# A change to a kernel

A Trainium2 kernel in raw Bass. Each change is traced through the code before it is run; then its result is given, and at the end why.

## The inputs

The reference program's inputs, by name, type and shape:

~~~text
L0_attn_x: float32 [4, 1024, 256]
L0_attn_Wqkvg: float32 [1024, 256]
L0_attn_bqkvg: float32 [1024]
L0_attn_wave_frequency: float32 [16]
L0_attn_wave_damping: float32 [16]
L0_attn_wave_phase: float32 [16]
L0_attn_field_coupling: float32 [16, 16]
L0_attn_Wout: float32 [256, 256]
L0_attn_bout: float32 [256]
L0_ffn_w_gate: float32 [704, 256]
L0_ffn_w_up: float32 [704, 256]
L0_ffn_w_down: float32 [256, 704]
L1_attn_w_qkv: float32 [256, 768]
L1_attn_w_out: float32 [256, 256]
L1_attn_b_out: float32 [256]
L1_ffn_Wr: float32 [256, 8]
L1_ffn_Wg: float32 [8, 256, 512]
L1_ffn_Wu: float32 [8, 256, 512]
L1_ffn_Wd: float32 [8, 512, 256]
L1_ffn_Sg: float32 [256, 512]
L1_ffn_Su: float32 [256, 512]
L1_ffn_Sd: float32 [512, 256]
~~~

## The kernel

This version passes the check below. Parts that the changes do not touch are left out, as marked.

~~~python
import concourse.bass as bass
from concourse import mybir
# ... lines 3 to 9 stand in the diff
AX = mybir.AxisListType
P = 128
B, N, D = 4, 1024, 256
T = B * N
NT = T // P
TB = N // P
KD = D // P
NCH = T // 512
# ... lines 18 to 23 left out
TWO_PI = 6.2831850
ROUND = 12582912.0
C_ID, C_IOTA, C_CAUSAL, C_CHAN = 0, 128, 640, 896
# ... lines 27 to 33 stand in the diff
E = 8
# ... lines 35 to 42 stand in the diff
NP = NT // 2
EARLY_AT = 76 * 1024
TOP = 133 * 1024
# ... lines 46 to 49 left out
def wait(eng, sem, n):
    if not isinstance(n, int) or n > 0:
        eng.wait_ge(sem, n)
def live(u, first, end):
    return not isinstance(u, int) or first <= u < end
def halves(c, h):
    return c // 2 * 3 + h if isinstance(c, int) else (c - h) + (c - h) // 2 + h
def build(nc, cst, xT, x, wqkvgT, wave_cols, bias_cols, coupling_rows, woutT, bout, wgu_rows, wd_rows, wqk_T, wo_rows, bo, wr, experts, out):
    ctx = ExitStack()
# ... lines 59 to 65 stand in the diff
            place["at"] += (size + 31) // 32 * 32
            place["top"] = max(place["top"], place["at"])
            return t
        def sem(name):
            return ctx.enter_context(nc.semaphore(name))
        arena = ctx.enter_context(nc.sbuf_tensor("arena", [P, 206 * 1024 // 4], F32))
        base = nc.sbuf_base - 206 * 1024
        PS = ctx.enter_context(nc.psum_tensor("PS", [P, 8, 512], F32))
        X = sb("X", [P, NT, D])
        C = sb("C", [P, C_END])
        ident = C[:, C_ID:C_ID + P]
        st6 = sb("st6", [P, 8, 6])
        mv = sb("mv", [P, 8, 2])
        rstd = sb("rstd", [P, 8])
# ... lines 80 to 88 stand in the diff
        eq, rq, eg, ek, rk = (sb(n, [P, 2, CH]) for n in ("eq", "rq", "eg", "ek", "rk"))
        qf, kf = sb("qf", [P, 2, CH]), sb("kf", [P, 2, CH])
        features_end = place["at"]
        MC = sb("MC", [P, KD, D])
        place["at"] += 3 * 4 * KD * D
# ... lines 94 to 98 left out
        Y = sb("Y", [P, KD, CH])
# ... lines 100 to 120 left out
        WD = sb("WD", [P, FT, D])
# ... lines 122 to 158 left out
        sc = sb("sc", [P, 4, D])
# ... lines 160 to 162 left out
        (c_ld, c_whi, c_wlo, c_wp, c_whi2, c_wlo2, c_xt, c_xhi, c_xlo, c_y, c_yhi, c_ylo, c_z, c_zhi, c_zlo, c_sim, c_max,
         c_exp, c_pt, c_phi, c_plo, c_pv, c_res, c_bias, c_mv, c_rs, c_ln) = (sem("c_" + n) for n in (
            "ld", "whi", "wlo", "wp", "whi2", "wlo2", "xt", "xhi", "xlo", "y", "yhi", "ylo", "z", "zhi", "zlo", "sim", "max",
            "exp", "pt", "phi", "plo", "pv", "res", "bias", "mv", "rs", "ln"))
        place["at"] = kept + EARLY_AT
        SWh, SWl = sb("SWh", [P, EW], F32R), sb("SWl", [P, EW], F32R)
        raw_at = place["at"]
        raw = sb("raw", [P, 2, EW])
# ... lines 171 to 176 stand in the diff
        xe = sb("xe", [P, 2, D])
        ye = sb("ye", [P, 2, D])
        assert place["at"] <= kept + TOP
# ... lines 180 to 185 stand in the diff
        xeh, xel = sb("xeh", [P, 2, KD, P], F32R), sb("xel", [P, 2, KD, P], F32R)
        slot_at = place["at"]
        EWs = sb("EWs", [P, 2 * SLOT], F32R)
        place["at"] = slot_at
        lg, ex_, oh1, oh2, tmp, sco, slot, tot, inc_ = (sb(n, [P, NT, E]) for n in (
# ... lines 191 to 193 left out
        rt = [sb(f"rt{i}", [P, NT]) for i in range(6)]
        r8 = [sb(f"r8{i}", [P, E]) for i in range(5)]
        bigt = sb("bigt", [P, NE + 1, E])
# ... lines 197 to 205 stand in the diff
        place["at"] = raw_at
# ... lines 207 to 220 stand in the diff
            sem(n) for n in ("ld_c", "ld_wq", "ld_wc", "ld_x", "ld_wo", "ld_cp", "ld_x0", "ld_x1", "s_out"))
        ld_xc = (ld_x0, ld_x1)
        (wq_hi, wq_lo, x_hi, x_lo, proj, act_q, dve_a, dve_v, act_s, dve_s, turns_done, pe_s) = (
            sem(n) for n in ("wq_hi", "wq_lo", "x_hi", "x_lo", "proj", "act_q", "dve_a", "dve_v",
                             "act_s", "dve_s", "turns_done", "pe_s"))
        (mix_set, kernel_set, mix_scaled, y_sum, coup, wave0, w_tail, oproj, ob_rows, ln_sum, ln_done) = (
            sem(n) for n in ("mix_set", "kernel_set", "mix_scaled", "y_sum", "coup", "wave0", "w_tail",
                             "oproj", "ob_rows", "ln_sum", "ln_done"))
        mv_done, rs_done, act_g, act_k = sem("mv_done"), sem("rs_done"), sem("act_g"), sem("act_k")
# ... lines 230 to 239 left out
        def _(sp):
            sp.dma_start(wraw[:], wqkvgT).then_inc(ld_wq, 16)
            for h in range(2):
                sp.dma_start(xraw[:, h], xT[:, :, h * CH:(h + 1) * CH]).then_inc(ld_xc[h], 16)
            sp.dma_start(woraw[:], woutT).then_inc(ld_wo, 16)
            sp.dma_start(ob[:], bout.partition_broadcast(2)).then_inc(ld_wo, 16)
            sp.dma_start(X[:], x).then_inc(ld_x, 16)
            with sp.Fori(1, B) as b:
                for h in range(2):
                    sp.wait_ge(x_hi, 2 * b + h - 1)
                    sp.wait_ge(x_lo, 2 * b + h - 1)
                    sp.dma_start(xraw[:, h], xT[:, :, bass.ds((2 * b + h) * CH, CH)]).then_inc(ld_xc[h], 16)
            sp.wait_ge(proj, 8 * 2 * B)
            sp.dma_start(wrow[:, 0], wgu_rows[:, 0]).then_inc(ld_b, 16)
            sp.dma_start(wrow[:, 1], wgu_rows[:, 1]).then_inc(ld_b2, 16)
            sp.dma_start(wrow[:, 2], wd_rows).then_inc(ld_b2, 16)
            sp.wait_ge(ln_done, B)
# ... lines 257 to 268 stand in the diff
            def store(i, h):
                sp.wait_ge(e_y, i + 1)
                sp.dma_start(YS[bass.ds(i * P, P)], ye[:, h]).then_inc(e_st[h], 16)
            with sp.Fori(0, NE // 2) as r:
# ... lines 273 to 275 left out
            with sp.Fori(0, NCH) as c:
                sp.wait_ge(d_ln, c + 1)
                sp.dma_start(out[:, bass.ds(4 * c, 4)], X[:, bass.ds(4 * c, 4)]).then_inc(s_out, 16)
            sp.wait_ge(s_out, 16 * NCH)
        @block.scalar
        def _(act):
# ... lines 282 to 284 left out
            act.dma_start(C[:], cst).then_inc(ld_c, 16)
            act.wait_ge(ld_wq, 16)
            for k in range(KD):
                act.activation(WQh[:, k], wraw[:, k], ACT.Copy).then_inc(wq_hi, 1)
            def split_x(b, h):
                act.wait_ge(ld_xc[h], 16 * (b + 1))
                wait(act, proj, 8 * (2 * b + h - 1))
                act.activation(xh[:, h], xraw[:, h], ACT.Copy).then_inc(x_hi, 1)
# ... lines 293 to 348 left out
            def normalise(b):
                act.wait_ge(rs_done, b + 1)
                for i in range(TB):
                    last_ = act.activation(X[:, b * TB + i], X[:, b * TB + i], ACT.Identity, scale=rstd[:, i:i + 1], bias=nmr[:, i:i + 1])
                last_.then_inc(ln_done, 1)
# ... lines 354 to 378 left out
            def x_high(u, par):
                act.wait_ge(xt, u + 1)
                wait(act, gu, 2 * (u - 1))
                act.activation(bxh[:, par].rearrange("p t k c -> p (t k c)"), PS[:, 4], ACT.Copy).then_inc(xt_hi, 1)
# ... lines 383 to 391 left out
            def normalise(v, par):
                act.wait_ge(b_rs, v + 1)
                for i in range(2):
                    last_ = act.activation(X[:, 2 * v + i], X[:, 2 * v + i], ACT.Identity, scale=brs[:, par, i:i + 1], bias=bnm[:, par, i:i + 1])
                last_.then_inc(b_ln, 1)
# ... lines 397 to 432 left out
            def x_high(c, h):
                act.wait_ge(c_xt, c + 1)
                wait(act, c_sim, 2 * c - 2)
                act.activation(XTh[:, h, :, P:], PS[:, 0:2], ACT.Copy).then_inc(c_xhi, 1)
                if h == 1:
                    act.activation(XTh[:, 1, :, 0:P], XTh[:, 0, :, CH:].bitcast(F32), ACT.Copy).then_inc(c_xhi, 1)
# ... lines 439 to 456 left out
            def normalise_chunk(c, h):
                act.wait_ge(c_rs, c + 1)
                for i in range(4):
                    last_ = act.activation(X[:, 4 * c + i], X[:, 4 * c + i], ACT.Identity, scale=crs[:, h, i:i + 1], bias=cnm[:, h, i:i + 1])
# ... lines 461 to 498 left out
            act.wait_ge(d_raw, 16)
            act.activation(SWh[:], raw[:, 1], ACT.Copy).then_inc(d_shi, 1)
            act.wait_ge(d_ld, 16)
            act.activation(wrh[:], wrr[:], ACT.Copy).then_inc(d_shi, 1)
            for c in range(NCH - 2, NCH + 1):
                step_chunk(c, c % 2)
            def x_high(n, h, bank):
                act.wait_ge(d_xt, n + 1)
                act.activation(DTh[:, h], PS[:, bank:bank + 2], ACT.Copy).then_inc(d_xhi, 1)
            def routed(c, h):
                wait(act, d_lt, c - 1)
                x_high(c, h, 4 * h)
            def logits(c, h):
                act.wait_ge(d_lt, c + 1)
                wait(act, d_lg, c - 1)
                act.activation(lgT[:, h], PS[0:E, 2 + h], ACT.Copy).then_inc(d_lth, 1)
# ... lines 515 to 517 left out
            with act.Fori(1, B) as b:
                for h in range(2):
                    routed(2 * b + h, h)
                    logits(2 * b + h - 1, 1 - h)
# ... lines 522 to 529 stand in the diff
                    act.activation(gs[:, j % 2], PS[:, 2 + 2 * (j % 2)], ACT.Silu).then_inc(d_si, 1)
                    act.wait_ge(d_hb, 4 * c + j + 1)
# ... lines 532 to 537 stand in the diff
                act.wait_ge(e_t, i + 1)
                wait(act, e_gu, i - 1)
                act.activation(xeh[:, h].rearrange("p a c -> p (a c)"), PS[:, h, 0:D], ACT.Copy).then_inc(e_xhi, 1)
# ... lines 541 to 544 left out
            def h_high_e(i, h):
                act.wait_ge(e_ht, i + 1)
                wait(act, e_dn, i - 1)
                act.activation(heh[:, h].rearrange("p a c -> p (a c)"), PS[:, 4 + h], ACT.Copy).then_inc(e_hhi, 1)
            def rows(i, h):
                act.dma_start(xe[:, h], XS[bass.ds(i * P, P)]).then_inc(d_xe[h], 16)
            def tile(i, h, first=False, final=False):
                if not first:
                    h_high_e(i - 1, 1 - h)
                silu_e(i, h)
                if not final:
# ... lines 556 to 594 stand in the diff
            split_low(0, 0)
            split_low(0, 1)
            pool.wait_ge(ld_c, 16)
# ... lines 598 to 673 left out
            def add_bias(c, h):
                pool.wait_ge(c_xt, c + 1)
                rows = X[:, bass.ds(4 * c, 4)]
# ... lines 677 to 705 left out
            def split_expert(e):
                if e == 1:
                    pool.wait_ge(d_raw, 32)
                else:
                    pool.wait_ge(d_raws[e % 2 + 1], 16 * (e // 2))
                if e >= 2:
                    used = pool.value_load(cum_tiles[0:1, e - 2:e - 1], min_val=1, max_val=NE)
                    pool.wait_ge(e_dn, used)
                hi, lo = (EWs[:, bass.ds(e % 2 * SLOT + i * EW, EW)].rearrange("p (n d) -> p n d", d=D) for i in range(2))
                src = raw[:, e % 2].rearrange("p (n d) -> p n d", d=D)
# ... lines 716 to 737 stand in the diff
                        pool.indirect_dma_start(out=gathered[c][:, j, t], out_offset=None, in_=YS,
                                                in_offset=bass.IndirectOffsetOnAxis(ap=pos[:, j, 4 * c + t:4 * c + t + 1], axis=0)
                                                ).then_inc(d_gr[c], 16)
            def deviation4(first, end):
                pool.wait_ge(d_mv, end)
                chunks = slice(first, end)
                eps, half = (C[:, at:at + 4].unsqueeze(1).to_broadcast([P, end - first, 4]) for at in (C_EPS, C_HALF))
                zeros = zrow[:, 0:4].unsqueeze(1).to_broadcast([P, end - first, 4])
                pool.tensor_tensor(rstd4[:, chunks], mv4[:, chunks, :, 1], eps, ALU.add)
                pool.tensor_tensor(nmr4[:, chunks], zeros, mv4[:, chunks, :, 0], ALU.subtract)
                pool.drain()
                pool.tensor_tensor(rstd4[:, chunks], rstd4[:, chunks], half, ALU.pow)
                pool.drain()
                pool.tensor_tensor(nmr4[:, chunks], nmr4[:, chunks], rstd4[:, chunks], ALU.mult).then_inc(d_rs, end - first)
            pool.wait_ge(e_st0, 16 * ((NE + 1) // 2))
# ... lines 753 to 761 stand in the diff
            dve.wait_ge(ld_cp, 16)
            dve.tensor_reduce(cs[:, 0], cpl[:], AX.X, ALU.max, negate=True).then_inc(dve_s, 1)
# ... lines 764 to 780 left out
            for k in range(KD):
                dve.wait_ge(wq_hi, k + 1)
                dve.tensor_tensor(WQl[:, k], wraw[:, k], WQh[:, k].bitcast(F32), ALU.subtract).then_inc(wq_lo, 1)
# ... lines 784 to 904 left out
            def statistics(b):
                dve.drain()
                for i in range(TB):
                    dve.bn_stats(st6[:, i], X[:, b * TB + i])
                dve.drain()
                for i in range(TB):
                    last_ = dve.bn_aggr(mv[:, i], st6[:, i])
                last_.then_inc(mv_done, 1)
# ... lines 913 to 985 left out
            def x_low(u, par):
                dve.wait_ge(xt_hi, u + 1)
                dve.tensor_tensor(bxl[:, par].rearrange("p t k c -> p (t k c)"), PS[:, 4],
                                  bxh[:, par].rearrange("p t k c -> p (t k c)").bitcast(F32), ALU.subtract).then_inc(xt_lo, 1)
# ... lines 990 to 994 left out
            def statistics(v, par):
                dve.drain()
                for i in range(2):
                    dve.bn_stats(st6[:, i], X[:, 2 * v + i])
                dve.drain()
                for i in range(2):
                    last_ = dve.bn_aggr(bmv[:, par, i], st6[:, i])
                last_.then_inc(b_mv, 1)
# ... lines 1003 to 1058 left out
            def x_low(c, h):
                dve.wait_ge(c_xhi, halves(c, h) + 1)
                dve.tensor_tensor(XTl[:, h, :, P:], PS[:, 0:2], XTh[:, h, :, P:].bitcast(F32), ALU.subtract).then_inc(c_xlo, 1)
                if h == 1:
                    dve.tensor_copy(XTl[:, 1, :, 0:P], XTl[:, 0, :, CH:].bitcast(F32)).then_inc(c_xlo, 1)
# ... lines 1064 to 1095 left out
            def statistics_chunk(c, h):
# ... lines 1097 to 1099 left out
                for i in range(4):
                    last_ = dve.bn_aggr(cmv[:, h, i], st6[:, i])
# ... lines 1102 to 1138 left out
            def copy_rows(n, c, h):
                wait(dve, d_xt, n - 1)
                dve.tensor_copy(dxc[:, h], X[:, bass.ds(4 * c, 4)]).then_inc(d_xc, 1)
            def x_low(n, h, bank):
                dve.wait_ge(d_xhi, n + 1)
                dve.tensor_tensor(DTl[:, h], PS[:, bank:bank + 2], DTh[:, h].bitcast(F32), ALU.subtract).then_inc(d_xlo, 1)
# ... lines 1145 to 1201 left out
            dve.tensor_tensor(ohr[:].rearrange("p (t e) -> p t e", e=E), oh1[:], oh2[:], ALU.add).then_inc(d_oh, 1)
            dve.tensor_tensor(rt[5][:], rt[2][:], rt[3][:], ALU.add)
            dve.drain()
            dve.tensor_scalar(rt[5][:], rt[5][:], 1e-20, None, ALU.add)
            dve.drain()
            dve.reciprocal(rt[5][:], rt[5][:])
# ... lines 1208 to 1213 stand in the diff
            for e in range(E):
                dve.tensor_tensor_scan(inc_[:, :, e], C[:, C_ONE:C_ONE + NT], tot[:, :, e], 0.0, ALU.mult, ALU.add)
            dve.drain()
            dve.tensor_tensor(slot[:], inc_[:], tot[:], ALU.subtract)
# ... lines 1218 to 1222 left out
            dve.tensor_tensor(slot[:], slot[:], PS[:, 4, 0:NT * E].rearrange("p (t e) -> p t e", e=E), ALU.add).then_inc(d_cnt, 1)
# ... lines 1224 to 1237 left out
            for j, oh in enumerate((oh1, oh2)):
                dve.tensor_tensor(tmp[:], slot[:], oh[:], ALU.mult)
                dve.drain()
# ... lines 1241 to 1246 stand in the diff
                dve.drain()
                for t in range(4):
                    at = 4 * c + t
                    dve.scalar_tensor_tensor(X[:, at], gathered[c][:, j, t], gate[:, j, at:at + 1], X[:, at], ALU.mult, ALU.add)
            def statistics(c):
                h = c % 2 * 4
                dve.drain()
                for i in range(4):
                    dve.bn_stats(st6[:, h + i], X[:, 4 * c + i])
                dve.drain()
# ... lines 1257 to 1285 stand in the diff
                                  xeh[:, h].rearrange("p a c -> p (a c)").bitcast(F32), ALU.subtract).then_inc(e_xlo, 1)
            def hidden_e(i, h):
                dve.wait_ge(e_si, i + 1)
                wait(dve, e_ht, i - 1)
                dve.tensor_tensor(hb[:, h], PS[:, 3], gs[:, h], ALU.mult).then_inc(e_hb, 1)
            def h_low_e(i, h):
                dve.wait_ge(e_hhi, i + 1)
                dve.tensor_tensor(hel[:, h].rearrange("p a c -> p (a c)"), PS[:, 4 + h],
                                  heh[:, h].rearrange("p a c -> p (a c)").bitcast(F32), ALU.subtract).then_inc(e_hlo, 1)
# ... lines 1295 to 1299 left out
            def tile(i, h, first=False, final=False):
                if not first:
                    h_low_e(i - 1, 1 - h)
                hidden_e(i, h)
                if not final:
# ... lines 1305 to 1318 stand in the diff
            tile(2, 0)
            with dve.Fori(1, (NE - 5) // 2) as r:
                tile(2 * r + 1, 1)
                tile(2 * r + 2, 0)
            for i in range(NE - 4, NE):
# ... lines 1324 to 1337 stand in the diff
                pe.matmul(out_, wh, vh, start=first, stop=False)
                pe.matmul(out_, wh, vl, start=False, stop=False)
                return pe.matmul(out_, wl, vh, start=False, stop=last_)
            def project(b, h):
                c = 2 * b + h
                pe.wait_ge(x_lo, c + 1)
                for j in ORDER[h]:
# ... lines 1345 to 1353 left out
                    for k in range(KD):
                        mm = three(PS[:, j], WQh[:, k, o * P:(o + 1) * P], WQl[:, k, o * P:(o + 1) * P],
                                   xh[:, h, k], xl[:, h, k], k == 0, k == KD - 1)
                    mm.then_inc(proj, 1)
            def couple(b, c):
                pe.wait_ge(mix_scaled, KD)
                pe.wait_ge(y_sum, b + 1)
                for m in range(KD):
                    pe.wait_ge(act_q, KD * c + m + 1)
                    for k in range(KD):
                        mm = pe.matmul(PS[:, m], MC[:, k, m * P:(m + 1) * P], Y[:, k], start=k == 0, stop=k == KD - 1)
                    mm.then_inc(coup, 1)
            def out_project(b, c):
# ... lines 1367 to 1373 left out
                for i in range(TB):
                    for k in range(KD):
                        mm = pe.matmul(PS[:, 2 + i // 2, (i % 2) * D:(i % 2 + 1) * D], Wv[:, b % 2, k, i * P:(i + 1) * P], woraw[:, k],
# ... lines 1377 to 1397 left out
            def weights_transpose(g):
# ... lines 1399 to 1404 left out
                for j in range(6):
                    if g < 4:
                        src = wrow[:, g // 2, j * D + (g % 2) * P:j * D + (g % 2 + 1) * P]
                    else:
                        i = 3 * (g - 4) + j // 2
                        src = wrow[:, 2, (j % 2) * FFP + i * P:(j % 2) * FFP + (i + 1) * P]
# ... lines 1411 to 1418 left out
            def x_transpose(u):
                pe.wait_ge(xq_b, u + 1)
                wait(pe, xt_lo, u)
                for j in range(2 * KD):
                    t = pe.transpose(PS[:, 4, j * P:(j + 1) * P], bq[:, j * P:(j + 1) * P], ident)
                t.then_inc(xt, 1)
            def gate_up(u, par, i):
                pe.wait_ge(xt_lo, u + 1)
                wait(pe, up_, 2 * u + i)
                for w in range(4):
                    n = slice((w % 2) * (FF // 2), (w % 2 + 1) * (FF // 2))
                    for k in range(KD):
                        g = 2 * (w // 2) + k
                        mm = three(PS[:, w, 0:FF // 2], bxh[:, par, i, k], bxl[:, par, i, k], WGh[:, g, n], WGl[:, g, n],
# ... lines 1433 to 1441 left out
            def down_(v, i):
                pe.wait_ge(ht_hi, 2 * v + i + 1)
                wait(pe, b_sum, v)
                for k in range(FT):
                    mm = pe.matmul(PS[:, 7, i * D:(i + 1) * D], htf[:, i, k], WD[:, k], start=k == 0, stop=k == FT - 1)
# ... lines 1447 to 1473 left out
            def fold():
                pe.wait_ge(c_wlo, 1)
                for j in range(2):
                    for m in range(KD):
                        for k in range(KD):
                            a = 0 if j == 0 else 1
                            r = 1 if j == 0 else 2
                            mm = three(PS[:, 2 + j, m * D:(m + 1) * D], cwh[:, a, k, m * P:(m + 1) * P], cwl[:, a, k, m * P:(m + 1) * P],
                                       cwh[:, r, k], cwl[:, r, k], k == 0, k == KD - 1)
                    mm.then_inc(c_wp, 1)
            def x_transpose(c, h):
                pe.wait_ge(b_ln, 2 * c + 2)
                if c == 1:
                    pe.wait_ge(c_xlo, 1)
                elif c > 1:
                    pe.wait_ge(c_zlo, halves(c - 1, 1 - h))
                for k in range(KD):
                    for w in range(4):
                        t = pe.transpose(PS[:, k, w * P:(w + 1) * P], X[:, 4 * c + w, k * P:(k + 1) * P], ident)
                t.then_inc(c_xt, 1)
            def queries(c, h):
# ... lines 1495 to 1498 left out
                for m in range(KD):
                    for k in range(KD):
                        mm = three(PS[:, 2 + m], QKh[:, 0, k, m * P:(m + 1) * P], QKl[:, 0, k, m * P:(m + 1) * P],
                                   XTh[:, h, k, P:], XTl[:, h, k, P:], k == 0, k == KD - 1)
                mm.then_inc(c_y, 1)
            def values(c, h):
                if not isinstance(c, int) or c + 1 < NCH:
                    pe.wait_ge(c_xlo, halves(c + 1, 1 - h) + 1)
                for w in range(4):
                    for k in range(KD):
                        at = slice(P + w * P, 2 * P + w * P)
                        mm = three(PS[:, w // 2, (w % 2) * D:(w % 2 + 1) * D], XTh[:, h, k, at], XTl[:, h, k, at],
                                   QKh[:, 1, k], QKl[:, 1, k], k == 0, k == KD - 1)
                mm.then_inc(c_z, 1)
            def scores(c, h):
                pe.wait_ge(c_ylo, c + 1)
                pe.wait_ge(c_xlo, halves(c, h) + 1 + h)
                for w in range(4):
                    if w % 2 == 0:
                        wait(pe, c_max, 2 * c - 1 + w // 2)
                    for k in range(KD):
                        mm = three(PS[:, 4 + w // 2, (w % 2) * D:(w % 2 + 1) * D], YTh[:, h, k, w * P:(w + 1) * P], YTl[:, h, k, w * P:(w + 1) * P],
# ... lines 1521 to 1531 left out
            def outputs(c, h):
# ... lines 1533 to 1535 left out
                for w in range(4):
                    pe.wait_ge(c_plo, 2 * c + w // 2 + 1)
                    js = (1,) if h == 0 and w == 0 else (0, 1)
                    for j in js:
                        mm = three(PS[:, 2 + w // 2, (w % 2) * D:(w % 2 + 1) * D], PTh[:, w, j * P:(j + 1) * P], PTl[:, w, j * P:(j + 1) * P],
# ... lines 1541 to 1576 left out
            def x_transpose(n, h, bank):
                pe.wait_ge(d_xc, n + 1)
                wait(pe, d_xlo, n - 1 if bank or not isinstance(n, int) else n)
                for k in range(KD):
                    for w in range(4):
                        t = pe.transpose(PS[:, bank + k, w * P:(w + 1) * P], dxc[:, h, w, k * P:(k + 1) * P], ident)
                t.then_inc(d_xt, 1)
            def router(c, h):
# ... lines 1585 to 1587 left out
                for k in range(KD):
                    mm = three(PS[0:E, 2 + h], wrh[:, k], wrl[:, k], DTh[:, h, k], DTl[:, h, k], k == 0, k == KD - 1)
                mm.then_inc(d_lt, 1)
            def by_token(c, h):
                if isinstance(c, int) and c == NCH - 1:
                    pe.wait_ge(d_lth, NCH)
                    pe.wait_ge(d_lgc, NCH - 2)
                for w in range(4):
                    t = pe.transpose(PS[:, 6 + h, w * E:(w + 1) * E], lgT[:, h, w * P:(w + 1) * P], ident[0:E, 0:E])
                t.then_inc(d_lg, 1)
            def route(c, h):
                x_transpose(c + 1, 1 - h, 4 - 4 * h)
                router(c, h)
            pe.wait_ge(d_slo, 2)
# ... lines 1602 to 1605 left out
            with pe.Fori(1, B - 1) as b:
                for h in range(2):
                    route(2 * b + h, h)
                    by_token(2 * b + h - 1, 1 - h)
            route(NCH - 2, 0)
            by_token(NCH - 3, 1)
# ... lines 1612 to 1626 stand in the diff
                            at = slice((w * KD + k) * EH + j * P, (w * KD + k) * EH + (j + 1) * P)
                            mm = three(PS[:, 2 + 2 * (j % 2) + w], SWh[:, at], SWl[:, at], DTh[:, h, k], DTl[:, h, k], k == 0, k == KD - 1)
                    mm.then_inc(d_gu, 1)
                if after:
                    x_transpose(NCH + c + 1, 1 - h, 0)
                for w in range(4):
# ... lines 1633 to 1638 stand in the diff
                                   SWh[:, at], SWl[:, at], j == 0, j == 3)
# ... lines 1640 to 1646 stand in the diff
                t.then_inc(e_t, 1)
            def gate_up_e(i, h, base_):
                pe.wait_ge(e_xlo, i + 1)
                wait(pe, e_hb, i)
                for w in range(2):
                    for k in range(KD):
                        at, lo = (bass.ds(base_ + i * EW + (w * KD + k) * EH, EH) for i in range(2))
                        mm = three(PS[:, 2 + w], xeh[:, h, k], xel[:, h, k], EWs[:, at], EWs[:, lo], k == 0, k == KD - 1)
                mm.then_inc(e_gu, 1)
# ... lines 1656 to 1661 left out
            def down_e(i, h, base_):
                pe.wait_ge(e_hlo, i + 1)
                wait(pe, e_y, i - 1)
                for j in range(4):
                    at, lo = (bass.ds(base_ + i * EW + 2 * KD * EH + j * D, D) for i in range(2))
                    mm = three(PS[:, 6 + h, 0:D], heh[:, h, j], hel[:, h, j], EWs[:, at], EWs[:, lo], j == 0, j == 3)
                mm.then_inc(e_dn, 1)
# ... lines 1669 to 1671 left out
            def tile(i, h, first=False, final=False):
                e = expert_of(i)
                if not first:
                    h_transpose_e(i - 1, 1 - h)
                pe.wait_ge(w_ready, e + 1)
                gate_up_e(i, h, e % 2 * SLOT)
                if not first:
                    before = expert_of(i - 1)
                if not final:
                    x_transpose_e(i + 1, 1 - h)
# ... lines 1682 to 1691 stand in the diff
            tile(1, 1)
            tile(2, 0)
            with pe.Fori(1, (NE - 5) // 2) as r:
# ... lines 1695 to 1700 left out
            pe.wait_ge(e_y, NE)
# ... lines 1702 to 1704 left out
def constants():
# ... lines 1706 to 1709 left out
    i, j = np.arange(P)[:, None], np.arange(2 * P)[None]
    c[:, C_CAUSAL:C_CAUSAL + 2 * P] = np.where(j >= i + P + 1, -1e30, 0.0)
    c[:, C_CHAN:C_CHAN + HD] = np.arange(P)[:, None] % HD == np.arange(HD)
    c[:, C_HALF:C_EPS] = -0.5
# ... lines 1714 to 1720 stand in the diff
    def by_channel(w):
        return np.ascontiguousarray(w.reshape(-1, P, w.shape[-1]).transpose(1, 0, 2))
    def expert(g, u, d):
        return np.concatenate([by_channel(w).reshape(P, -1) for w in (g, u, d)], 1)
# ... lines 1725 to 1763 left out
~~~

## The check

Each version is built for the chip and then run in the instruction-level simulator with its race detector on. The run must end, and the outputs must be finite and agree with the reference within bounds. A version can fail by a data race, a semaphore race, a deadlock, NaN or inf, wrong values, a read of memory that it has not written, or a refusal by the build. The simulator fills memory that was never written with NaN and refuses most reads of bytes that still belong to an earlier tile.

## Change 1, to the kernel above

~~~diff
--- before.py
+++ after.py
@@ -3,7 +3,7 @@
 from contextlib import ExitStack
 F32 = mybir.dt.float32
 F32R = mybir.dt.float32r
-BF16 = mybir.dt.bfloat16
+BF16, F16 = mybir.dt.bfloat16, mybir.dt.float16
 U32, U16 = mybir.dt.uint32, mybir.dt.uint16
 ALU = mybir.AluOpType
 ACT = mybir.ActivationFunctionType
@@ -27,7 +27,8 @@
 C_HALF = 912
 C_EPS = 920
 C_TRI, C_ONE, C_DOWN = 928, 1056, 1184
-C_END = 1192
+C_TOKEN = 1192
+C_END = 1224
 FF = 704
 FFP = 768
 FT = FFP // P
@@ -35,8 +36,10 @@
 EH = 512
 EW = 2 * KD * EH + EH // P * D
 SLOT = 2 * EW
-EARLY = 4
+EARLY = 1
 NE = 2 * NT + E - 1
+TOKEN_0 = T // 2
+GROUPS = ((2, 4),) + tuple((i, min(i + 4, NE)) for i in range(4, NE, 4))
 ORDER = ((0, 1, 6, 7, 4, 5, 2, 3), (4, 5, 2, 3, 0, 1, 6, 7))
 COLUMN = (0, 1, 6, 7, 2, 3, 4, 5)
 FEATURE = ((1, 5, 3), (3, 5, 1))
@@ -59,7 +62,7 @@
     with ctx:
         place = {"at": 0, "top": 0}
         def sb(name, shape, dt=F32):
-            size = 2 if dt == BF16 else 4
+            size = 2 if dt in (BF16, F16) else 4
             for s in shape[1:]:
                 size *= s
             t = nc.alloc_sbuf_tensor_at(name, shape, dt, offset=base + place["at"])
@@ -80,9 +83,9 @@
         zrow = sb("zrow", [P, D])
         kept = place["at"]
         XS = nc.dram_tensor("tokens_by_expert", [NE * P, D], F32).ap()
+        XD = nc.dram_tensor("tokens", [T, D], F32).ap()
         YS = nc.dram_tensor("expert_outputs", [NE * P, D], F32).ap()
         ld_b2 = sem("ld_b2")
-        z_set, z_fill = sem("z_set"), sem("z_fill")
         WQh, WQl = sb("WQh", [P, KD, 4 * D], F32R), sb("WQl", [P, KD, 4 * D], F32R)
         xraw = sb("xraw", [P, 2, KD, CH])
         xh, xl = sb("xh", [P, 2, KD, CH], F32R), sb("xl", [P, 2, KD, CH], F32R)
@@ -171,6 +174,7 @@
         wrr = sb("wrr", [P, KD, E])
         wrh, wrl = sb("wrh", [P, KD, E], F32R), sb("wrl", [P, KD, E], F32R)
         pos = sb("pos", [P, 2, NT], mybir.dt.int32)
+        token_of = sb("token_of", [P, NE], mybir.dt.int32)
         gate = sb("gate", [P, 2, NT])
         of_tile = sb("of_tile", [P, NE + 1], mybir.dt.int32)
         cum_tiles = sb("cum_tiles", [P, E], mybir.dt.int32)
@@ -180,6 +184,8 @@
         Hh, Hl = sb("Hh", [P, 4, CH], F32R), sb("Hl", [P, 4, CH], F32R)
         gs, hb = sb("gs", [P, 2, EH]), sb("hb", [P, 2, EH])
         heh, hel = sb("heh", [P, 2, 4, P], F32R), sb("hel", [P, 2, 4, P], F32R)
+        odd_rows = sb("odd_rows", [P, 4, D])
+        assert place["at"] <= 206 * 1024, place["at"]
         place["at"] = kept
         dxc = sb("dxc", [P, 2, 4, D])
         DTh, DTl = sb("DTh", [P, 2, KD, CH], F32R), sb("DTl", [P, 2, KD, CH], F32R)
@@ -197,9 +203,9 @@
         posf = sb("posf", [P, 2, NT])
         past = sb("past", [P, NE + 1])
         lgT = sb("lgT", [E, 2, CH])
-        assert place["at"] <= slot_at + 4 * SLOT
-        place["at"] = slot_at + 4 * SLOT
-        SH = sb("SH", [P, 4 * EARLY, D])
+        tile_of, row_of = sb("tile_of", [P, 2, NT]), sb("row_of", [P, 2, NT])
+        in_tile = sb("in_tile", [P, 2, NT, NE], F16)
+        in_row = sb("in_row", [P, 2, NT, P], F16)
         assert place["at"] <= slot_at + 8 * SLOT
         place["at"] = slot_at
         gathered = [sb(f"gathered{c}", [P, 2, 4, D]) for c in range(6)]
@@ -207,14 +213,18 @@
         gathered += [sb(f"gathered{c}", [P, 2, 4, D]) for c in range(6, NCH)]
         mv4 = sb("mv4", [P, NCH, 4, 2])
         rstd4, nmr4 = sb("rstd4", [P, NCH, 4]), sb("nmr4", [P, NCH, 4])
-        d_sum, d_cnt, d_lt, d_lth = sem("d_sum"), sem("d_cnt"), sem("d_lt"), sem("d_lth")
-        (d_ld, d_xc, d_xt, d_xhi, d_xlo, d_lg, d_lgc, d_max, d_exp, d_oh, d_pre, d_route, d_sc, d_raw, d_shi, d_slo, d_gu, d_si,
+        d_cnt, d_lt, d_lth = sem("d_cnt"), sem("d_lt"), sem("d_lth")
+        (d_ld, d_xc, d_xt, d_xhi, d_xlo, d_lg, d_lgc, d_max, d_exp, d_oh, d_pre, d_route, d_raw, d_shi, d_slo, d_gu, d_si,
          d_hb, d_hhi, d_hlo, d_dn, d_add, d_xe0, d_xe1, e_t, e_xhi, e_xlo, e_gu, e_si, e_hb, e_ht, e_hhi, e_hlo, e_dn, e_y,
          e_st0, e_st1, w_ready, d_mv, d_rs, d_ln) = (sem("d_" + n) for n in (
-            "ld", "xc", "xt", "xhi", "xlo", "lg", "lgc", "max", "exp", "oh", "pre", "route", "sc", "raw", "shi", "slo", "gu", "si",
+            "ld", "xc", "xt", "xhi", "xlo", "lg", "lgc", "max", "exp", "oh", "pre", "route", "raw", "shi", "slo", "gu", "si",
             "hb", "hhi", "hlo", "dn", "add", "xe0", "xe1", "et", "exhi", "exlo", "egu", "esi", "ehb", "eht", "ehhi", "ehlo",
             "edn", "ey", "est0", "est1", "wready", "mv", "rs", "ln"))
         d_gr = [sem("d_gathered" + str(i)) for i in range(NCH)]
+        x_kept, d_tile, d_row, d_token, d_table, d_token_of, d_stage0, d_stage1, d_rows, d_row0, d_row1 = (
+            sem("d_" + n) for n in ("x_kept", "tile", "row", "token", "table", "token_of", "stage0", "stage1", "rows", "row0", "row1"))
+        d_stage = (d_stage0, d_stage1)
+        stage = (dxc[:, 0], odd_rows[:])
         d_xe, e_st = (d_xe0, d_xe1), (e_st0, e_st1)
         d_raws = [sem("d_raw_" + n) for n in ("0", "even", "odd")]
         (ld_c, ld_wq, ld_wc, ld_x, ld_wo, ld_cp, ld_x0, ld_x1, s_out) = (
@@ -257,12 +267,13 @@
             sp.dma_start(cw[:, 0:2], wqk_T).then_inc(c_ld, 16)
             sp.dma_start(cw[:, 2], wo_rows).then_inc(c_ld, 16)
             sp.dma_start(ob2[:], bo.partition_broadcast(P)).then_inc(c_ld, 16)
-            sp.wait_ge(z_set, 1)
-            sp.dma_start(XS.rearrange("(n p) d -> p n d", p=P), zrow[:, :].unsqueeze(1).to_broadcast([P, NE, D])).then_inc(z_fill, 16)
             sp.wait_ge(b_ln, NP)
             sp.dma_start(raw[:, 1], experts[E]).then_inc(d_raw, 16)
             sp.dma_start(wrr[:], wr).then_inc(d_ld, 16)
             sp.dma_start(raw[:, 0], experts[0]).then_inc(d_raws[0], 16)
+            with sp.Fori(0, NCH) as c:
+                sp.wait_ge(c_ln, c + 1)
+                sp.dma_start(XD.rearrange("(n p) d -> p n d", p=P)[:, bass.ds(4 * c, 4)], X[:, bass.ds(4 * c, 4)]).then_inc(x_kept, 16)
             sp.wait_ge(d_shi, 1)
             sp.wait_ge(d_slo, 1)
             sp.dma_start(raw[:, 1], experts[1]).then_inc(d_raw, 16)
@@ -522,8 +533,21 @@
             logits(NCH - 1, 1)
             act.wait_ge(d_max, 1)
             act.activation(ex_[:], lg[:], ACT.Exp).then_inc(d_exp, 1)
+            x_high(NCH, 0, 0)
             act.preload_act_table(ACT.Silu)
-            def shared(c, h, after=True):
+            act.wait_ge(d_tile, 1)
+            for t in range(NT):
+                act.activation(in_tile[:, :, t], in_tile[:, :, t], ACT.Copy, scale=C[:, C_TOKEN + t:C_TOKEN + t + 1]).then_inc(d_token, 1)
+            def normalise(c):
+                act.wait_ge(d_rs, c + 1)
+                for i in range(4):
+                    last_ = act.activation(X[:, 4 * c + i], X[:, 4 * c + i], ACT.Identity, scale=rstd4[:, c, i:i + 1], bias=nmr4[:, c, i:i + 1])
+                last_.then_inc(d_ln, 1)
+            def first_expert_high():
+                act.wait_ge(d_token_of, 1)
+                act.wait_ge(d_raws[0], 16)
+                act.activation(EWs[:, 0:EW], raw[:, 0], ACT.Copy).then_inc(d_shi, 1)
+            def shared(c, h, after=True, between=()):
                 for j in range(4):
                     act.wait_ge(d_gu, 4 * c + j + 1)
                     wait(act, d_hb, 4 * c + j - 1)
@@ -532,6 +556,10 @@
                     if j == 0:
                         wait(act, d_dn, 2 * c)
                     act.activation(Hh[:, j], hb[:, j % 2], ACT.Copy).then_inc(d_hhi, 1)
+                    if c == 0 and j == 1:
+                        first_expert_high()
+                    if j < len(between) and between[j] is not None:
+                        normalise(between[j])
                 if after:
                     x_high(NCH + c + 1, 1 - h, 0)
             def x_high_e(i, h):
@@ -556,39 +584,31 @@
                     x_high_e(i + 1, 1 - h)
                     if not isinstance(i, int) or i + 3 < NE:
                         rows(i + 3, 1 - h)
-            x_high(NCH, 0, 0)
             shared(0, 0)
-            shared(1, 1)
-            with act.Fori(1, EARLY // 2) as b:
-                for h in range(2):
-                    shared(2 * b + h, h)
-            act.wait_ge(d_route, 1)
-            act.wait_ge(d_raws[0], 16)
-            act.activation(EWs[:, 0:EW], raw[:, 0], ACT.Copy).then_inc(d_shi, 1)
-            act.wait_ge(d_sc, 16 * 2 * NT)
-            rows(0, 0)
-            rows(1, 1)
             x_high_e(0, 0)
+            act.wait_ge(d_rows, 16)
             rows(2, 0)
             tile(0, 0, first=True)
-            tile(1, 1)
-            tile(2, 0)
-            with act.Fori(1, (NE - 5) // 2) as r:
-                tile(2 * r + 1, 1)
-                tile(2 * r + 2, 0)
-            for i in range(NE - 4, NE):
+            act.wait_ge(d_rows, 16 * 2)
+            for i in range(1, 5):
+                tile(i, i % 2)
+            with act.Fori(0, NE // 4 - 2) as g:
+                act.wait_ge(d_rows, 16 * g + 48)
+                for i in range(5, 9):
+                    tile(4 * g + i, i % 2)
+            act.wait_ge(d_rows, 16 * len(GROUPS))
+            for i in range(4 * (NE // 4) - 3, NE):
                 tile(i, i % 2, final=i == NE - 1)
             h_high_e(NE - 1, 0)
-            for c in range(EARLY, NCH):
-                shared(c, c % 2, c < NCH - 1)
-            for c in range(NCH):
-                act.wait_ge(d_rs, c + 1)
-                for i in range(4):
-                    last_ = act.activation(X[:, 4 * c + i], X[:, 4 * c + i], ACT.Identity, scale=rstd4[:, c, i:i + 1], bias=nmr4[:, c, i:i + 1])
-                last_.then_inc(d_ln, 1)
+            for c in range(EARLY, NCH - 2):
+                shared(c, c % 2)
+            shared(NCH - 2, 0, between=(None, None, None, 0))
+            shared(NCH - 1, 1, False, between=(1, 2, 3, 4))
+            for c in range(5, NCH):
+                normalise(c)
         @block.gpsimd
         def _(pool):
-            pool.memset(zrow[:], 0.0).then_inc(z_set, 1)
+            pool.memset(zrow[:], 0.0)
             def split_low(b, h):
                 pool.wait_ge(x_hi, 2 * b + h + 1)
                 pool.tensor_tensor(xl[:, h], xraw[:, h], xh[:, h].bitcast(F32), ALU.subtract).then_inc(x_lo, 1)
@@ -716,22 +736,35 @@
                 pool.tensor_tensor(hi, src, zrow[:, :].unsqueeze(1).to_broadcast([P, EW // D, D]), ALU.add)
                 pool.drain()
                 pool.tensor_tensor(lo, src, hi.bitcast(F32), ALU.subtract).then_inc(w_ready, 1)
-            pool.wait_ge(z_fill, 16)
-            pool.wait_ge(d_route, 1)
-            for t in range(NT):
-                for j in range(2):
-                    pool.indirect_dma_start(out=XS, out_offset=bass.IndirectOffsetOnAxis(ap=pos[:, j, t:t + 1], axis=0),
-                                            in_=X[:, t], in_offset=None).then_inc(d_sc, 16)
-            pool.wait_ge(d_sc, 16 * 2 * NT)
-            pool.wait_ge(d_add, 2 * EARLY)
-            pool.tensor_tensor(X[:, 0:4 * EARLY], SH[:], X[:, 0:4 * EARLY], ALU.add).then_inc(d_sum, 1)
-            pool.wait_ge(d_sum, 1)
-            pool.wait_ge(w_ready, 1)
+            def fetch(out_, i, done):
+                pool.indirect_dma_start(out=out_, out_offset=None, in_=XD,
+                                        in_offset=bass.IndirectOffsetOnAxis(ap=token_of[:, i:i + 1], axis=0)).then_inc(done, 16)
+            def keep(g):
+                first, end = GROUPS[g]
+                pool.wait_ge(d_stage[g % 2], 16 * sum(GROUPS[n][1] - GROUPS[n][0] for n in range(g % 2, g + 1, 2)))
+                pool.dma_start(XS[first * P:end * P].rearrange("(n p) d -> p n d", p=P), stage[g % 2][:, 0:end - first]).then_inc(d_rows, 16)
+            def gather_tokens(first, end):
+                for g in range(first, end):
+                    if g >= 2:
+                        pool.wait_ge(d_rows, 16 * (g - 1))
+                    for n, i in enumerate(range(*GROUPS[g])):
+                        fetch(stage[g % 2][:, n], i, d_stage[g % 2])
+                    if g > first:
+                        keep(g - 1)
+                keep(end - 1)
+            pool.wait_ge(x_kept, 16 * NCH)
+            pool.wait_ge(d_token_of, 1)
+            for i in range(2):
+                fetch(xe[:, i], i, (d_row0, d_row1)[i])
+            gather_tokens(0, 4)
             split_expert(1)
+            gather_tokens(4, 8)
             for e in range(2, E):
                 pool.wait_ge(w_ready, e - 1)
                 pool.dma_start(raw[:, e % 2], experts[e]).then_inc(d_raws[e % 2 + 1], 16)
                 split_expert(e)
+                if e < 4:
+                    gather_tokens(8 * (e - 1), min(8 * e, len(GROUPS)))
             def gather(c):
                 for t in range(4):
                     for j in range(2):
@@ -753,9 +786,7 @@
             pool.wait_ge(e_st1, 16 * (NE // 2))
             for c in range(NCH):
                 gather(c)
-                if c == 5:
-                    deviation4(0, 2)
-            for chunks in ((2, 6), (6, 7), (7, 8)):
+            for chunks in ((0, 3), (3, 5), (5, 6), (6, 7), (7, 8)):
                 deviation4(*chunks)
         @block.vector
         def _(dve):
@@ -1208,6 +1239,7 @@
             dve.drain()
             for j in range(2):
                 dve.tensor_tensor(gate[:, j], rt[2 + j][:], rt[5][:], ALU.mult)
+            x_low(NCH, 0, 0)
             dve.wait_ge(d_pre, 2)
             dve.tensor_copy(tot[:], PS[:, 5, 0:NT * E].rearrange("p (t e) -> p t e", e=E))
             dve.drain()
@@ -1241,6 +1273,27 @@
                 dve.tensor_reduce(posf[:, j], tmp[:], AX.X, ALU.add)
                 dve.drain()
             dve.tensor_copy(pos[:], posf[:]).then_inc(d_route, 1)
+            dve.tensor_scalar(tile_of[:], posf[:], 1.0 / P, 0.5 / P - 0.5, ALU.mult, ALU.add)
+            dve.drain()
+            dve.tensor_scalar(tile_of[:], tile_of[:], ROUND, ROUND, ALU.add, ALU.subtract)
+            dve.drain()
+            dve.scalar_tensor_tensor(row_of[:], tile_of[:], -float(P), posf[:], ALU.mult, ALU.add)
+            for j in range(2):
+                last_ = dve.tensor_tensor(in_tile[:, j], C[:, C_IOTA:C_IOTA + NE].unsqueeze(1).to_broadcast([P, NT, NE]),
+                                          tile_of[:, j].unsqueeze(2).to_broadcast([P, NT, NE]), ALU.is_equal)
+            last_.then_inc(d_tile, 1)
+            dve.drain()
+            for q in range(4):
+                some = slice(q * NT // 4, (q + 1) * NT // 4)
+                for j in range(2):
+                    last_ = dve.tensor_tensor(in_row[:, j, some], C[:, C_IOTA:C_IOTA + P].unsqueeze(1).to_broadcast([P, NT // 4, P]),
+                                              row_of[:, j, some].unsqueeze(2).to_broadcast([P, NT // 4, P]), ALU.is_equal)
+                last_.then_inc(d_row, 1)
+            dve.wait_ge(d_table, 1)
+            dve.tensor_scalar(token_of[:], PS[:, 6, 0:NE], float(TOKEN_0), None, ALU.add).then_inc(d_token_of, 1)
+            def first_expert_low():
+                dve.wait_ge(d_shi, 3)
+                dve.tensor_tensor(EWs[:, EW:SLOT], raw[:, 0], EWs[:, 0:EW].bitcast(F32), ALU.subtract).then_inc(w_ready, 1)
             def gated(c, j):
                 if j == 0:
                     dve.wait_ge(d_gr[c], 16 * 8)
@@ -1257,29 +1310,32 @@
                 for i in range(4):
                     last_ = dve.bn_aggr(mv4[:, c, i], st6[:, h + i])
                 last_.then_inc(d_mv, 1)
-            def shared(c, h, early, after=True, done=()):
+            def shared(c, h, after=True, add=(), done=()):
+                if c == 0:
+                    dve.wait_ge(x_kept, 16 * NCH)
                 for j in range(4):
                     dve.wait_ge(d_si, 4 * c + j + 1)
                     wait(dve, d_hhi, 4 * c + j - 1)
                     dve.tensor_tensor(hb[:, j % 2], PS[:, 3 + 2 * (j % 2)], gs[:, j % 2], ALU.mult).then_inc(d_hb, 1)
                     dve.wait_ge(d_hhi, 4 * c + j + 1)
                     dve.tensor_tensor(Hl[:, j], hb[:, j % 2], Hh[:, j].bitcast(F32), ALU.subtract).then_inc(d_hlo, 1)
-                    if done:
-                        gated(done[j // 2], j % 2)
+                    if c == 0 and j == 2:
+                        first_expert_low()
+                    if len(add) == 2:
+                        gated(add[j // 2], j % 2)
+                    elif add and j % 2:
+                        gated(add[0], j // 2)
                 if after:
                     x_low(NCH + c + 1, 1 - h, 0)
-                    if not isinstance(c, int) or c + 2 < NCH:
+                    if 0 < c < NCH - 2:
                         copy_rows(NCH + c + 2, c + 2, h)
                 for d in done:
                     statistics(d)
                 for w in range(2):
                     dve.wait_ge(d_dn, 2 * c + w + 1)
-                    rows = (SH if early else X)[:, bass.ds(4 * c + 2 * w, 2)]
+                    rows = X[:, 4 * c + 2 * w:4 * c + 2 * w + 2]
                     src = PS[:, 6 + w].rearrange("p (t d) -> p t d", d=D)
-                    if early:
-                        dve.tensor_copy(rows, src).then_inc(d_add, 1)
-                    else:
-                        dve.tensor_tensor(rows, src, rows, ALU.add).then_inc(d_add, 1)
+                    dve.tensor_tensor(rows, src, rows, ALU.add).then_inc(d_add, 1)
             def x_low_e(i, h):
                 dve.wait_ge(e_xhi, i + 1)
                 dve.tensor_tensor(xel[:, h].rearrange("p a c -> p (a c)"), PS[:, h, 0:D],
@@ -1305,14 +1361,7 @@
                     x_low_e(i + 1, 1 - h)
                 if not first:
                     y_out(i - 1, 1 - h)
-            x_low(NCH, 0, 0)
-            shared(0, 0, True)
-            shared(1, 1, True)
-            with dve.Fori(1, EARLY // 2) as b:
-                for h in range(2):
-                    shared(2 * b + h, h, True)
-            dve.wait_ge(d_shi, 3)
-            dve.tensor_tensor(EWs[:, EW:SLOT], raw[:, 0], EWs[:, 0:EW].bitcast(F32), ALU.subtract).then_inc(w_ready, 1)
+            shared(0, 0)
             x_low_e(0, 0)
             tile(0, 0, first=True)
             tile(1, 1)
@@ -1324,14 +1373,16 @@
                 tile(i, i % 2, final=i == NE - 1)
             h_low_e(NE - 1, 0)
             y_out(NE - 1, 0)
-            dve.wait_ge(d_sum, 1)
-            for c in range(EARLY, NCH):
-                s = c - EARLY
-                shared(c, c % 2, False, c < NCH - 1, (2 * s - 2, 2 * s - 1) if s else ())
-            for c in range(2 * (NCH - EARLY) - 2, NCH):
-                gated(c, 0)
-                gated(c, 1)
-                statistics(c)
+            dve.wait_ge(d_rows, 16 * len(GROUPS))
+            copy_rows(NCH + 2, 2, 0)
+            shared(1, 1)
+            shared(2, 0, True, (0,), (0,))
+            shared(3, 1, True, (1,), (1,))
+            shared(4, 0, True, (2,), (2,))
+            shared(5, 1, True, (3, 4), (3, 4))
+            shared(6, 0, True, (5,), (5,))
+            shared(7, 1, False, (6, 7), (6,))
+            statistics(NCH - 1)
         @block.tensor
         def _(pe):
             def three(out_, wh, wl, vh, vl, first, last_):
@@ -1612,15 +1663,25 @@
             router(NCH - 1, 1)
             by_token(NCH - 2, 0)
             by_token(NCH - 1, 1)
+            x_transpose(NCH, 0, 0)
             pe.wait_ge(d_oh, 1)
             pe.matmul(PS[:, 4, 0:NT * E], tri[:], ohr[:], start=True, stop=True).then_inc(d_pre, 1)
             pe.matmul(PS[:, 5, 0:NT * E], ones[:], ohr[:], start=True, stop=True).then_inc(d_pre, 1)
-            x_transpose(NCH, 0, 0)
+            def token_table():
+                for t in range(NT):
+                    pe.wait_ge(d_token, t + 1)
+                    if t % (NT // 4) == 0:
+                        pe.wait_ge(d_row, 4 * t // NT + 1)
+                    for j in range(2):
+                        mm = pe.matmul(PS[:, 6, 0:NE], in_row[:, j, t], in_tile[:, j, t], start=t + j == 0, stop=t + j == NT)
+                mm.then_inc(d_table, 1)
             def shared(c, h, after=True):
                 pe.wait_ge(d_xlo, c + NCH + 1)
                 for j in range(4):
+                    if c == 0 and j == 2:
+                        token_table()
                     wait(pe, d_hb, 4 * c + j - 1)
-                    if isinstance(c, int) and c == 0 and j == 1:
+                    if c == 0 and j == 1:
                         pe.wait_ge(d_cnt, 1)
                     for w in range(2):
                         for k in range(KD):
@@ -1633,6 +1694,8 @@
                     if w == 0:
                         pe.wait_ge(d_hlo, 4 * c + 4)
                         wait(pe, d_add, 2 * c)
+                        if c == 0:
+                            pe.wait_ge(d_token_of, 1)
                     for j in range(4):
                         at = slice(2 * KD * EH + j * D, 2 * KD * EH + (j + 1) * D)
                         mm = three(PS[:, 6 + w // 2, (w % 2) * D:(w % 2 + 1) * D], Hh[:, j, w * P:(w + 1) * P], Hl[:, j, w * P:(w + 1) * P],
@@ -1640,7 +1703,10 @@
                     if w % 2:
                         mm.then_inc(d_dn, 1)
             def x_transpose_e(i, h):
-                pe.wait_ge(d_xe[h], 8 * (i - h) + 16)
+                if isinstance(i, int) and i < 2:
+                    pe.wait_ge((d_row0, d_row1)[i], 16)
+                else:
+                    pe.wait_ge(d_xe[h], 8 * (i - h))
                 wait(pe, e_xlo, i - 1)
                 for k in range(KD):
                     t = pe.transpose(PS[:, h, k * P:(k + 1) * P], xe[:, h, k * P:(k + 1) * P], ident)
@@ -1682,10 +1748,6 @@
                 if not first:
                     down_e(i - 1, 1 - h, before % 2 * SLOT)
             shared(0, 0)
-            shared(1, 1)
-            with pe.Fori(1, EARLY // 2) as b:
-                for h in range(2):
-                    shared(2 * b + h, h)
             pe.wait_ge(d_add, 2 * EARLY)
             x_transpose_e(0, 0)
             tile(0, 0, first=True)
@@ -1714,7 +1776,8 @@
     c[:, C_EPS:C_TRI] = EPS
     c[:, C_TRI:C_ONE] = np.arange(P)[:, None] < np.arange(P)[None]
     c[:, C_ONE:C_DOWN] = 1.0
-    c[:, C_DOWN:C_END] = E - np.arange(E)
+    c[:, C_DOWN:C_TOKEN] = E - np.arange(E)
+    c[:, C_TOKEN:C_END] = np.arange(P)[:, None] + P * np.arange(NT) - TOKEN_0
     return c
 def layout(**a):
     import numpy as np
~~~

### Trace

1. The diff, hunk by hunk.
 - Imports and constants: adds `F16`, `C_TOKEN` and `C_END = 1224`, and sets `EARLY` to 1. `GROUPS` has 18 entries: (2,4), (4,8), ..., (68,71).
 - Memory: adds `XD`, `token_of`, `odd_rows`, `tile_of`, `row_of`, `in_tile` and `in_row`; drops `SH`, `z_set` and `z_fill`.
 - Semaphores: drops `d_sum` and `d_sc`; adds `x_kept` through `d_row1`.
 - SP: stores X chunks to `XD` in place of the zero fill.
 - Activation: scales `in_tile`, moves `first_expert_high` into `shared(0)`, waits on `d_rows`.
 - Pool: the scatter becomes gathers (`fetch`, `keep`, `gather_tokens`); `pool.wait_ge(w_ready, 1)` before `split_expert(1)` is removed.
 - Vector: builds the tables and `token_of`, runs `first_expert_low` inside `shared(0)`, re-pairs the late chunks.
 - Tensor: moves a transpose, adds `token_table` in bank 6, uses `d_row0`/`d_row1`.

2. Space. `kept` = 32768 + 4896 + 192 + 64 + 32 + 1024 = 38976. From `kept + 77824`: SWh/SWl 24576, raw 24576, the small tables with `token_of` 1312, xe/ye 4096. That reaches 171360, under `kept + TOP` = 175168. Adding 32768 for Hh..hel and 4096 for `odd_rows` gives 208224, against 210944. It fits.

3. The `EWs` overlay is 49152 bytes. The printed members are nine of 1024, rt 768, r8 160, bigt 2304, posf 256, past 288, lgT 4096, tile_of/row_of 512, in_tile 9088 and in_row 16384, in total 43072. Lines 191 to 193 are left out, so 6080 bytes remain for them. No refusal can be shown.

4. Does the table give the right tokens? Each slot collects at most one product of 1 and `p + 128t - 2048`. Those integers are at most 2048 in size, exact in F16, and the sum is fp32. An empty slot yields 0, and adding `TOKEN_0` makes it 2048, a valid row of `XD`. `start` holds only at t=0, j=0; `stop` only at t=31, j=1, where t+j = 32.

5. Is bank 6 safe? `shared` uses banks 2 to 5 for gate and up. The down product into bank 6 waits on `d_token_of`, which follows the Vector read. This bank is ordered.

6. Is there a cycle around `d_table`? Vector waits for it before `shared(0)`. Tensor reaches `token_table` after j=0 and j=1, which need `d_xlo` 9 and `d_cnt`; both are incremented earlier on Vector. Activation emits `d_token` before its `shared(0)`. No cycle appears; the place of `copy_rows(NCH, ...)` is left out.

7. X against `XD`. The stores wait on `c_ln`, and Vector's `shared(0)` waits `x_kept` for 128 before it adds into X. The gathers wait for the same full count. Closed.

8. Staging. `dxc[:, 0]` was last read by `x_transpose(NCH, 0, 0)`, whose result precedes `d_token_of` through the Vector chain. The next writer, `copy_rows(NCH + 2, 2, 0)`, waits `d_rows` for 288 = 16*18. The calls issue 4 + 4 + 8 + 2 = 18 groups. Closed.

9. Overwriting the tables. Activation writes `EWs[:, 0:EW]` after `d_token_of`; Pool writes slot 1 after the same wait. The matmuls that read `in_row` and `in_tile` are finished by then.

10. `w_ready` has two incrementing engines. Vector increments it in `first_expert_low` (expert 0, in `shared(0)` at j=2). Pool increments it at the end of each `split_expert`. Formerly Pool waited for `w_ready` 1 before `split_expert(1)`, so the value 1 always meant expert 0. What orders them now? Pool waits `x_kept`, `d_token_of`, its own `d_stage` and `d_rows`, then `d_raw` 32. The second `d_raw` load hangs on `d_shi` 1 and `d_slo` 1, which concern the shared weights. `d_token_of` comes before `first_expert_low` on Vector. Nothing in that chain follows Vector's increment.

11. First trip of Pool's expert loop, e=2: `pool.wait_ge(w_ready, e - 1)` is a wait for 1. Pool's own split of expert 1 may already have made it 1. The next line loads `experts[2]` into `raw[:, 0]`, which Activation copies from and Vector subtracts from in the `first_expert` functions. `gather_tokens(4, 8)` lies between, but it waits only for Pool's DMAs. So the wait can be met by either increment, and its protection of `raw[:, 0]` is gone. For e=3 the wait is for 2, which takes both increments.

12. Does Tensor's wait suffer too? `pe.wait_ge(w_ready, e + 1)` at e=0 asks for 1. Before it, `pe.wait_ge(d_add, 2 * EARLY)` waits for 2, which Vector increments after `first_expert_low`. Expert 0's data is therefore ready there. Pool's wait has no such line.

13. `d_rows` with several DMAs. In `gather_tokens(0, 4)`, at g=3 the fetch waits `d_rows` for 32, then `keep(2)` is issued; after the loop `keep(3)` waits only for `d_stage`. Both can be in flight on `d_rows`. Activation's first trip waits for `16 * g + 48` = 48. The Trainium skill's DMA page states that two DMAs in flight sharing one semaphore can fill a lower count with increments of the later one. The same pairing recurs at `keep(6)`/`keep(7)`. So 48 need not mean group 2 has landed, a second ambiguous wait. If same-queue DMAs were taken as ordered this one would vanish; step 11 would not.

14. The rest. `rows(2, 0)` waits 16, covering tiles 2 and 3; tile 1 fetches row 4 after 32. `d_row0` and `d_row1` each carry one DMA. `ACT.Copy` with a pointer scale is within the ScalarE operand forms.

15. Ranking. The missing order between the two `w_ready` increments exists on every schedule as a matter of waits, and the wait at e=2 can be met by either. The data race on `raw[:, 0]` follows from that same wait. The `d_rows` pairing is another semaphore fault. The forecast is a semaphore race, with a data race on `raw[:, 0]` as the nearest alternative report.

Verdict before the run: it fails with a semaphore race (chance of passing: 13 in 100).

### Result

The version failed with a semaphore race.

~~~text
SemaphoreRace: Activation (I-9593) waits for semaphore $214 d_rows >= 48, which can be met by Pool (I-2039) (incremented it to 48) and also by Pool (I-2039) (incremented it to 48), Pool (I-2041) (incremented it to 64), Pool (I-2073) (incremented it to 80): on hardware the wait may pass after either.
~~~

## Trying a fix

Step 13: `keep(2)` (I-2039, to 48) and `keep(3)` (I-2041, to 64) overlap; I-2073, `keep(4)`, makes 80. The closing `keep` needs a `d_rows` wait. Steps 10 and 11 name the `w_ready` slip, mended before `split_expert(1)`.

~~~diff
--- before.py
+++ after.py
@@ -752,4 +752,5 @@
                     if g > first:
                         keep(g - 1)
+                pool.wait_ge(d_rows, 16 * (end - 1))
                 keep(end - 1)
             pool.wait_ge(x_kept, 16 * NCH)
@@ -758,4 +759,5 @@
                 fetch(xe[:, i], i, (d_row0, d_row1)[i])
             gather_tokens(0, 4)
+            pool.wait_ge(w_ready, 1)
             split_expert(1)
             gather_tokens(4, 8)
~~~

Each `keep(n)` now follows a wait for 16 * n, so every later `d_rows` increment is ordered behind the counted ones, at 48 as at each call's end. Pool's `w_ready` increment now follows Vector's, which depends on none of Pool's. Neither wait closes a cycle in printed code, and no space changes. The risk is a further fault in the late chunks or overlays, hidden until now, which rests partly on left-out lines. Chance of passing: 80 in 100.

The patched version passed the check.

The run confirms that with both waits no race is reported and the check passes; the patched version was not run on a chip. The patch cures the fault, at the cost of the overlap between the last two stores of each `gather_tokens` call. The `w_ready` hunk closes the second fault by the code, but no run tested either hunk alone. It also holds Pool before `split_expert(1)` until Vector has finished expert 0.

## Why change 1 failed

The rule is that an increment which a wait does not count, and which could help to meet it in place of one that it does count, must be ordered after that wait, or after the increments which it does count. The Trainium skill's DMA page is the source for two DMAs in flight meeting a lower count between them. The same page says that issue from one queue does not order their writes.

Before the change Activation waited for all of `d_sc`, `16 * 2 * NT`, before it read any row of `XS`, so no intermediate count had a meaning. A chip could be harmed: Activation could load rows of `XS` not yet written.

For `w_ready` the rule is the same: a wait for 1 that alone has to show expert 0 ready needs every other increment placed behind Vector's or behind the wait itself. Pool's increment in `split_expert(1)` comes before Pool's wait at e=2, so only the first way was open to it. The removed `pool.wait_ge(w_ready, 1)` supplied that.

The trace in hindsight. The trace reached the outcome mainly by another cause: step 15 ranked `w_ready` first, while the reported wait stood in step 13, which step 15 named only as another semaphore fault. Step 13 decides. Its list of pairs is short: `keep(14)`/`keep(15)` and `keep(16)`/`keep(17)` recur as well, and the patched version closes all four.

Step 8 looks only at `copy_rows`; Pool's own refill of `stage[0]` at g=4 also waits `d_rows` for 48, but it comes behind the `pool.drain()` in `split_expert(1)`, and at g=8 (112) and g=16 (240) behind those in `split_expert(2)` and `split_expert(3)`.

Step 11's remark on e=3 does not hold by count alone, since Pool's splits of experts 1 and 2 also make 2. It holds because `split_expert(2)` first waits for `e_dn`, which follows Vector's increment through `d_add`.

The `w_ready` finding of steps 10 and 11 fits the code. Whether the checker would report it alone was not run. Steps 3 and 6 left doubts on lines left out; the pass clears both, because the patched version has the same allocations and differs only by added waits.

To carry over. When a change lets several DMAs or several engines raise one semaphore, list at each wait the increments that it does not count, including that of the last DMA issued after a loop, and check that each is ordered after the wait or after the increments that the wait counts.
